# A change to a kernel

A Trainium2 kernel in raw Bass. Each change is traced through the code before it is run; then its result is given, and at the end why.

## The inputs

The reference program's inputs, by name, type and shape:

~~~text
x: float32 [8, 256, 512]
ctx_2048: float32 [8, 256, 512]
g_xattn: float32 [1]
g_ffn: float32 [1]
L0_xattn_time_decay: float32 [512]
L0_xattn_time_first: float32 [512]
L0_ffn_Wg: float32 [512, 4]
L0_ffn_bg: float32 [4]
L0_ffn_W1: float32 [4, 512, 2048]
L0_ffn_W2: float32 [4, 2048, 512]
~~~

## The kernel

This version passes the check below. Parts that the changes do not touch are left out, as marked.

~~~python
from contextlib import ExitStack
import math
import numpy as np
import concourse.bass as bass
from concourse import mybir
P = 128
BATCH, SEQ, D = 8, 256, 512
N = BATCH * SEQ
E, H, TOPK = 4, 2048, 2
CAP = N // E
TT = N // P
CT = D // P
HT = H // P
ST = CAP // P
SPT = SEQ // P
GROUPS = (1, 2, 2, 2, 1)
NG = len(GROUPS)
FIRST = tuple(SPT * sum(GROUPS[:g]) for g in range(NG + 1))
UNITS = NG * CT
UN = 2 * SEQ
RING = 8
SHIFT = 7.5
# ... lines 23 to 29 left out
EPS = 1e-5
# ... lines 31 to 42 left out
C_ID, C_TRI, C_GRP, C_IOTA, C_TOK, C_RESET, C_ONE, C_LANE = 0, 128, 256, 384, 512, 528, 656, 664
C_ALL = C_LANE + ROUNDS
# ... lines 45 to 48 left out
def tiles_of(g):
    return range(FIRST[g], FIRST[g + 1])
def runs(a, b):
    cuts = [a] + [t for t in range(a + 1, b) if t % RING == 0] + [b]
# ... lines 53 to 66 stand in the diff
    g = step // CT - 1
    if g < 0:
        return []
    k = step % CT
    tiles = tiles_of(g)
    return [tiles[k]] if k < len(tiles) else []
def constant_table():
    t = np.zeros((P, C_ALL), np.float32)
    t[:, C_ID:C_ID + P] = np.eye(P)
    t[:, C_TRI:C_TRI + P] = np.triu(np.ones((P, P)), 1)
    t[:, C_GRP:C_GRP + P] = np.kron(np.ones((Q, Q)), np.kron(np.eye(E), np.ones((LANES, LANES))))
    t[:, C_ONE:C_ONE + LANES] = np.tile(np.eye(LANES), (P // LANES, 1))
    t[:, C_IOTA:C_IOTA + P] = np.arange(P)
    t[:, C_TOK:C_TOK + TT] = np.arange(TT)[None] * P + np.arange(P)[:, None]
# ... lines 81 to 84 left out
def program(nc, x, ctx_in, w1, w2, scalars, consts, out):
    xn2_table = nc.dram_tensor("xn2_table", (N, D), F32, kind="Internal").ap()
# ... lines 87 to 94 left out
    with stack:
        def sb(name, shape, dt=F32):
            return stack.enter_context(nc.sbuf_tensor(name, shape, dt))
        def sem(name):
            return stack.enter_context(nc.semaphore(name))
# ... lines 100 to 103 left out
        cst = sb("cst", [P, C_ALL])
        ident = cst[:, C_ID:C_ID + P]
        tri16 = sb("tri16", [P, P], BF16)
        ones16 = sb("ones16", [P, P], BF16)
# ... lines 108 to 116 left out
        eps = sb("eps", [P, 1])
        chan = sb("chan", [P, 7, CT])
        r2_all = sb("r2_all", [P, TT])
# ... lines 120 to 130 left out
        x_sb = rows[:, :].rearrange("p (t d) -> p t d", t=TT)
# ... lines 132 to 144 left out
        num = part(arena, at, (2, UN))
        rden = part(arena, at, (2, UN))
        y_a = part(arena, at, (2, UN))
        x1t = part(arena, at, (2, CT, UN))
        xn2 = part(arena, at, (RING, D))
        state = part(arena, at, (2, 2 * UN + 8))
        lgt = part(arena, at, (UN,))
        burnt = part(arena, at, (2, H // 2), BF16)
# ... lines 153 to 161 left out
        w2_hi = part(arena, at, (HT, D), F16)
        w2_lo = part(arena, at, (HT, D), F16)
        h_hi = part(arena, at, (HT, CAP), F16)
        h_lo = part(arena, at, (HT, CAP), F16)
        tok = part(arena, at, (ST, D))
# ... lines 167 to 169 left out
        y_c = part(arena, at, (2, D))
        assert at[0] <= 23 * 1024
        spent = h_f[:, :, :].rearrange("p a c -> p (a c)").bitcast(BF16).rearrange("p (a c) -> p a c", a=2)
        hot = part(arena, at, (TT, P), F16)
        assert at[0] <= 24 * 1024
        bn1 = sb("bn1", [P, TT, 6])
        mv1 = sb("mv1", [P, TT, 2])
# ... lines 177 to 184 stand in the diff
        bn2 = sb("bn2", [P, TT - EDGE2[NG - 1], 6])
        mv2 = sb("mv2", [P, TT - EDGE2[NG - 1], 2])
        mhalf = sb("mhalf", [P, TT])
        lg = sb("lg", [P, TT, E])
# ... lines 189 to 201 left out
        group16 = sb("group16", [P, P], F16)
# ... lines 203 to 210 left out
        vals = sb("vals", [P, E, TT, 4], F16)
        rest = sb("rest", [P, E, TT])
# ... lines 213 to 231 left out
        s_cst = sem("constants_landed")
# ... lines 233 to 239 left out
        s_x = [sem(f"x_landed_{k}") for k in range(FIRST[2] // 2 + SPT // 2 + NG - 2)]
        s_c0 = [sem(f"ctx_landed_tile_{k}") for k in range(SPT)]
        s_c = [sem(f"ctx_landed_{k}") for k in range(NG + 1)]
        s_x1st = [sem(f"x1_stored_{g}") for g in range(NG)]
        s_xn2st = [sem(f"xn2_stored_{g}") for g in range(NG)]
# ... lines 245 to 247 left out
        setup_d = sem("setup_dve")
        setup_a = sem("setup_act")
        setup_p = sem("setup_pe")
        s_zero = sem("decay_cleared")
        s_decay = sem("decay_ready")
# ... lines 253 to 258 stand in the diff
        s_ek = sem("ek_rows_ready")
        s_m = sem("m_rows_ready")
        s_kv = sem("m_and_ek_transposed")
# ... lines 262 to 265 left out
        s_num = sem("num_ready")
        s_ln = sem("ln_done")
        s_r = sem("rden_ready")
        s_y = sem("y_ready")
        s_x1t = sem("x1t_ready")
# ... lines 271 to 275 left out
        s_neg2 = sem("neg2_done")
        s_sq2 = sem("squares_summed")
        s_bn2 = sem("bn2_done")
# ... lines 279 to 285 stand in the diff
        b_rsum = sem("softmax_sum_ready")
        b_wide = sem("wide_probs_ready")
        b_lanes = sem("lanes_filled")
# ... lines 289 to 337 left out
        def hold(eng, name):
            eng.sem_inc(passed[name], 1)
# ... lines 340 to 342 left out
        def piece_of(t):
            return t if t < SPT else t // 2 + 1 if t < FIRST[2] else FIRST[2] // 2 + group_of(t) - 1
# ... lines 345 to 350 left out
        def length(u):
            return GROUPS[u // CT] * SEQ
# ... lines 353 to 356 left out
        def _(sp):
            def rows_of(v, first, last):
                return v[:, first:last, :]
            for t in range(SPT):
                sp.dma_start(x_sb[:, t:t + 1, :], rows_of(x_v, t, t + 1)).then_inc(s_x[piece_of(t)], 16)
            sp.dma_start(cst[:, 0:C_TRI], consts[:, 0:C_TRI]).then_inc(s_id, 16)
            sp.wait_ge(s_x[piece_of(SPT - 1)], 16)
            for t in range(FIRST[1], FIRST[2], 2):
                sp.dma_start(x_sb[:, t:t + 2, :], rows_of(x_v, t, t + 2)).then_inc(s_x[piece_of(t)], 16)
            a, b = FIRST[1], FIRST[2]
            sp.dma_start(c_sb[:, a:b, :], rows_of(c_v, a, b)).then_inc(s_c[1], 16)
            sp.dma_start(cst[:, C_TRI:], consts[:, C_TRI:]).then_inc(s_cst, 16)
            a, b = FIRST[2], FIRST[3]
            sp.dma_start(x_sb[:, a:b, :], rows_of(x_v, a, b)).then_inc(s_x[piece_of(a)], 16)
            sp.dma_start(c_sb[:, a:RING, :], rows_of(c_v, a, RING)).then_inc(s_c[2], 16)
            for g in range(3, NG):
                a, b = FIRST[g], FIRST[g + 1]
                sp.dma_start(x_sb[:, a:b, :], rows_of(x_v, a, b)).then_inc(s_x[piece_of(a)], 16)
            start(sp, s_w1, s_w2)
            sp.wait_ge(s_m, FIRST[3] - RING)
            sp.dma_start(c_sb[:, 0:FIRST[3] - RING, :], rows_of(c_v, RING, FIRST[3])).then_inc(s_c[3], 16)
            sp.wait_ge(s_m, FIRST[4] - RING)
            sp.dma_start(c_sb[:, FIRST[3] - RING:FIRST[4] - RING, :], rows_of(c_v, FIRST[3], FIRST[4])).then_inc(s_c[4], 16)
            sp.dma_start(w1_raw[:, :, :], w1_v[:, 0]).then_inc(s_w1, 16)
            sp.wait_ge(s_m, FIRST[5] - RING)
            sp.dma_start(c_sb[:, FIRST[4] - RING:FIRST[5] - RING, :], rows_of(c_v, FIRST[4], FIRST[5])).then_inc(s_c[5], 16)
            def store_x1(g):
                a, b = FIRST[g], FIRST[g + 1]
                sp.wait_ge(s_x1, b)
# ... lines 386 to 392 stand in the diff
                for g in groups:
                    sp.wait_ge(s_x1st[g], 16)
                a, b = k * HT // CT, (k + 1) * HT // CT
                sp.dma_start(w2_raw[:, a:b, :], w2_v[:, 0, a:b, :]).then_inc(s_w2q[k], 16)
            for g in range(NG - 2):
# ... lines 398 to 400 left out
            store_x1(NG - 2)
            store_x1(NG - 1)
            first_w2(1, (2,))
            store_xn2(NG - 2)
            store_xn2(NG - 1)
            first_w2(2, (3,))
            first_w2(3, (4,))
            with sp.Fori(1, E) as e:
                sp.wait_ge(c_w1hi, START + e * CT)
                sp.wait_ge(c_w1lo, START + e * CT)
                sp.dma_start(w1_raw[:, :, :], w1_v[:, bass.ds(e, 1)].rearrange("p a k h -> p (a k) h")).then_inc(s_w1, 16)
                sp.wait_ge(c_w2hi, START + e * HT)
                sp.wait_ge(c_w2lo, START + e * HT)
                sp.dma_start(w2_raw[:, :, :], w2_v[:, bass.ds(e, 1)].rearrange("p a t d -> p (a t) d")).then_inc(s_w2, 16)
        @block.tensor
        def _(pe):
            start(pe, b_prefix, c_tokt, c_h, c_y)
            def kv(u):
                g, ct = u // CT, u % CT
                if u >= 2:
                    pe.wait_ge(s_den if GROUPS[g] > 1 else s_num, u - 1)
                for i, t in enumerate(tiles_of(g)):
                    if ct == 0:
                        pe.wait_ge(s_ek, t + 1)
                    nc.tensor.transpose(pair(u, length(u) + i * P, length(u) + (i + 1) * P), ek[:, t % RING, ct * P:(ct + 1) * P], ident)
                if u >= 2:
                    pe.wait_ge(s_num, u - 1)
# ... lines 428 to 432 left out
            def xt(u):
                g, ct = u // CT, u % CT
                if u >= 1:
                    pe.wait_ge(s_x1t, u)
# ... lines 437 to 439 left out
            def residual_rows(t):
                g = group_of(t)
                part_t = slice((t - FIRST[g]) * P, (t - FIRST[g] + 1) * P)
                pe.wait_ge(s_x1t, CT * (g + 1))
                if 2 <= t < FIRST[NG - 1]:
                    pe.wait_ge(s_x1, t - 1)
                for k in range(CT):
                    last = nc.tensor.transpose(ps[:, PR[t], k * P:(k + 1) * P], x1t[:, g % 2, k, part_t], ident)
                last.then_inc(s_row, 1)
            def router(u):
                g, ct, q = u // CT, u % CT, u // CT % (NG - 1)
                cols = slice(0, length(u)) if g < NG - 1 else slice(UN - length(u), UN)
                pe.wait_ge(s_x1t, u + 1)
                if u == 0:
                    pe.wait_ge(setup_d, 6)
                if u == COPY_AT:
                    pe.wait_ge(s_ltc, 1)
                nc.tensor.matmul(ps[32 * q:32 * q + E, PL, cols], wg_c[:, ct, :], x1t[:, g % 2, ct, 0:length(u)],
# ... lines 458 to 467 left out
            pe.wait_ge(setup_d, 2)
            for k in range(CT):
                last = nc.tensor.matmul(ps[:, PL, 0:E], ones32[:, :], wg_raw[:, k, :], start=k == 0, stop=k == CT - 1)
            last.then_inc(setup_p, 1)
# ... lines 472 to 482 stand in the diff
                residual_rows(t)
            router(UNITS - 1)
            router_rows(1)
            def top_everywhere(count, m, bank):
                pe.wait_ge(c_wtop, START + count)
                nc.tensor.transpose(ps[:, bank, 0:P], wtop[:, m:m + 1].to_broadcast([P, P]), ident).then_inc(c_topt, 1)
            for i in range(TT // Q):
                if i % (TT // Q // 2) == 0:
                    pe.wait_ge(b_wide, i // (TT // Q // 2) + 1)
                last = nc.tensor.transpose(ps[:, 0, i * P:(i + 1) * P], prob_x[:, i, :], ident)
            last.then_inc(b_lanes, 1)
# ... lines 494 to 500 stand in the diff
            pe.wait_ge(b_flags, START + 2)
            f = flags[:, :, :, :].rearrange("p a e t -> p (a e t)")
            nc.tensor.matmul(ps[:, PF, 0:2 * E * TT], tri16[:, :], f, start=True, stop=True).then_inc(b_prefix, 1)
            nc.tensor.matmul(ps[:, PG, 0:2 * E * TT], ones16[:, :], f, start=True, stop=True).then_inc(b_prefix, 1)
# ... lines 505 to 509 left out
            def next_list(e):
                for t in range(TT):
                    if t % (TT // 2) == 0:
                        pe.wait_ge(b_hot, e * 2 + t // (TT // 2) + 3)
                    some = put[:, e + 1, t, :] if isinstance(e, int) else \
                        put[:, bass.ds(e + 1, 1), t, :].rearrange("p a c -> p (a c)")
                    last = nc.tensor.matmul(ps[:, PI, 0:ST * 4], hot[:, t, :], some,
# ... lines 517 to 618 left out
        def _(act):
# ... lines 620 to 626 left out
            def first_scale(t):
                act.wait_ge(s_mv1, t + 1)
                nc.scalar.activation(var1[:, t:t + 1], mv1[:, t, 1:2], ACT.Ln, bias=eps[:, :]).then_inc(s_lnv, 1)
                act.wait_ge(s_lnv, t + 1)
                nc.scalar.activation(r1[:, t:t + 1], var1[:, t:t + 1], ACT.Exp, scale=-0.5).then_inc(s_r0, 1)
            def set_decay(k, part):
                act.wait_ge(s_zero, k + 1)
                v = decay[:, k, part * UN:(part + 1) * UN].rearrange("p (b s) -> p b s", s=SEQ)[:, :, 1:SEQ]
                nc.scalar.activation(v, v, ACT.Identity, bias=chan[:, 1, k:k + 1]).then_inc(s_decay, 1)
            def exp_rows(t):
                if t < SPT:
                    act.wait_ge(s_nb0, t + 1)
                    act.wait_ge(s_r0, t + 1)
                else:
                    act.wait_ge(s_nb, 2 * max(g for g in range(len(EDGE1)) if EDGE1[g] <= t))
                if t >= RING:
                    act.wait_ge(s_kv, CT * (group_of(t - RING) + 1))
                nc.scalar.activation(ek[:, t % RING, :], x_sb[:, t, :], ACT.Exp,
                                     bias=nb1[:, t:t + 1], scale=r1[:, t:t + 1]).then_inc(s_ek, 1)
            act.wait_ge(s_eps, 1)
            first_scale(0)
            nc.scalar.activation(chan[:, 0, :], td[:, 0, :], ACT.Exp).then_inc(setup_a, 1)
            exp_rows(0)
            act.wait_ge(setup_a, 2)
            nc.scalar.activation(chan[:, 1, :], chan[:, 0, :], ACT.Exp, scale=-1.0).then_inc(setup_a, 1)
            first_scale(1)
            act.wait_ge(setup_d, 4)
            nc.scalar.activation(chan[:, 3, :], chan[:, 2, :], ACT.Exp, scale=-1.0).then_inc(setup_a, 1)
            nc.scalar.activation(chan[:, 5, :], chan[:, 4, :], ACT.Exp).then_inc(setup_a, 1)
# ... lines 656 to 660 left out
            def take_rows(t):
                act.wait_ge(s_row, t + 1)
                if t >= FIRST[NG - 1]:
                    act.wait_ge(s_bn2, t - EDGE2[NG - 1] + 1)
                nc.scalar.activation(x_sb[:, t, :], ps[:, PR[t], :], ACT.Copy, accum_out=sum2[:, t:t + 1]).then_inc(s_x1, 1)
            def sum_squares(t):
                act.wait_ge(s_x1, t + 1)
                nc.scalar.activation(neg2[:, t:t + 1], sum2[:, t:t + 1], ACT.Copy, scale=-1.0 / D).then_inc(s_neg2, 1)
# ... lines 669 to 674 stand in the diff
                if u >= 2:
                    act.wait_ge(s_y, u - 1)
                nc.scalar.activation(rden[:, u % 2, cols], den[:, u % 2, cols], ACT.Ln,
                                     scale=chan[:, 5, u % CT:u % CT + 1]).then_inc(s_ln, 1)
                act.wait_ge(s_ln, u + 1)
                nc.scalar.activation(rden[:, u % 2, cols], rden[:, u % 2, cols], ACT.Exp, scale=-1.0).then_inc(s_r, 1)
            def router_copy(part):
# ... lines 682 to 689 stand in the diff
                                     scale=1.0 / H, accum_out=wmax[:, 0, j:j + 1]).then_inc(c_w1sum, 1)
            for u in range(UNITS):
                one_over_den(u)
                if u in (2, 3):
                    set_decay(2 * u - CT, 1)
                    set_decay(2 * u - CT + 1, 1)
                for t in ROWS_IN.get(u, ()):
                    exp_rows(t)
# ... lines 698 to 711 stand in the diff
            nc.scalar.activation(pex[:, :, :], pex[:, :, :], ACT.Exp).then_inc(b_exp, 1)
            for j in range(len(SUMS) + 1, 2 * CT):
                w1_half_row(j)
            def w1_high(e):
                act.wait_ge(c_down, START + 2 * e + 1)
                for k in range(CT):
                    nc.scalar.activation(w1_hi[:, k, :], w1_raw[:, k, :], ACT.Copy, scale=down[:, 0:1]).then_inc(c_w1hi, 1)
            def w1_magnitudes(e):
                act.wait_ge(s_w1, START + (e + 1) * 16)
                act.wait_ge(c_hlo, START + e * HT)
                for k in range(CT):
                    act.wait_ge(c_w1sum, START + 2 * CT + (e - 1) * CT + max(k - 1, 0))
                    nc.scalar.activation(spent[:, k % 2, :], w1_raw[:, k, :], ACT.Abs, scale=1.0 / H,
                                         accum_out=wmax[:, 0, k:k + 1]).then_inc(c_w1sum, 1)
            def w2_magnitudes(e, parts=range(CT)):
# ... lines 727 to 729 left out
                for k in parts:
                    if isinstance(e, int) and e == 0:
                        act.wait_ge(s_w2q[k], 16)
                    some = w2_raw[:, k * HT // CT:(k + 1) * HT // CT, :].rearrange("p a b -> p (a b)")
                    act.wait_ge(c_w2sum, START + e * CT + max(k - 1, 0))
                    nc.scalar.activation(spent[:, k % 2, :], some, ACT.Abs, scale=1.0 / (HT * D // CT),
                                         accum_out=wmax[:, 1, k:k + 1]).then_inc(c_w2sum, 1)
# ... lines 737 to 740 left out
            def gelu_and_w2(e):
                act.wait_ge(c_down, START + 2 * e + 2)
                act.wait_ge(c_y, START + e * ST)
                hold(act, "act")
                with act.Fori(0, HT // HB) as g:
                    for q in range(HB):
                        at = g * HB + q
                        nc.scalar.activation(w2_hi[:, bass.ds(at, 1), :].rearrange("p a d -> p (a d)"),
                                             w2_raw[:, bass.ds(at, 1), :].rearrange("p a d -> p (a d)"),
                                             ACT.Copy, scale=down[:, 1:2]).then_inc(c_w2hi, 1)
                        act.wait_ge(c_h, START + e * HT + at + 1)
                        act.wait_ge(c_hlo, START + e * HT + g * HB + q - HB + 1)
# ... lines 753 to 758 stand in the diff
            w1_high(0)
            w2_magnitudes(0, (2, 3))
            for n in range(CT):
# ... lines 762 to 773 left out
        def _(pool):
            start(pool, c_wall)
            nc.gpsimd.memset(mhalf[:, :], -0.5).then_inc(s_mhalf, 1)
            pool.wait_ge(s_mhalf, 1)
            nc.gpsimd.tensor_scalar(var2[:, :], mhalf[:, :], 1.0, None, ALU.add).then_inc(s_mhalf, 1)
# ... lines 779 to 793 stand in the diff
                elif t < RING:
                    pool.wait_ge(s_c[2], 16)
                else:
                    pool.wait_ge(s_c[group_of(t) + 1 if t >= FIRST[3] else 3], 16)
                pool.wait_ge(s_ek, t + 1)
                if t == SPT:
                    pool.wait_ge(s_m, SPT)
                hold(pool, "pool")
                nc.gpsimd.tensor_tensor(mv[:, t % RING, :], ek[:, t % RING, :], c_sb[:, t % RING, :], ALU.mult).then_inc(s_m, 1)
            def quotient(u):
                cols = slice(0, length(u))
                pool.wait_ge(s_r, u + 1)
                pool.wait_ge(s_num, u + 1)
                if u >= 2:
                    pool.wait_ge(s_x1t, u - 1)
# ... lines 809 to 830 stand in the diff
                hold(pool, "pool")
                nc.gpsimd.tensor_scalar(xn2[:, t % RING, :], x_sb[:, t, :], neg2[:, t:t + 1], r2_all[:, t:t + 1],
                                        ALU.add, ALU.mult).then_inc(s_xn2, 1)
# ... lines 834 to 840 stand in the diff
                    m_rows(t)
# ... lines 842 to 850 stand in the diff
                hold(pool, "pool")
                nc.gpsimd.partition_all_reduce(wall[:, m:m + 1], wtop[:, m:m + 1], P, RMAX).then_inc(c_wall, 1)
            def gather(e):
                pool.wait_ge(b_taken, 2 * e + 1)
                hold(pool, "pool")
# ... lines 856 to 859 left out
            def scatter(e, tiles):
                for s in tiles:
                    pool.wait_ge(c_yout, START + e * ST + s + 1)
                    hold(pool, "pool")
                    nc.gpsimd.indirect_dma_start(out_rows, bass.IndirectOffsetOnAxis(ap=idx[:, e, s:s + 1], axis=0),
                                                 y_c[:, s % 2, :], None,
                                                 bounds_check=N - 1, compute_op=ALU.add).then_inc(c_add[s % 2], 16)
# ... lines 867 to 875 stand in the diff
            nc.gpsimd.memset(none[:, :], 0).then_inc(c_zero, 1)
            pool.wait_ge(c_zero, 1)
            nc.gpsimd.indirect_dma_start(tok[:, 0, :], None, xn2_table, bass.IndirectOffsetOnAxis(ap=none[:, 0:1], axis=0),
# ... lines 879 to 881 left out
            nc.gpsimd.partition_all_reduce(wfirst[:, :], r2_all[:, 0:2], P, RMAX).then_inc(c_first, 1)
# ... lines 883 to 894 left out
        def _(dve):
            nc.vector.memset(eps[:, :], EPS).then_inc(s_eps, 1)
            nc.vector.memset(ones32[:, :], 1.0 / D).then_inc(setup_d, 1)
            nc.vector.memset(ps[:, PL, :], 0.0).then_inc(setup_d, 1)
            def moments(t):
                dve.wait_ge(s_x[piece_of(t)], 16)
                nc.vector.bn_stats(bn1[:, t, :], x_sb[:, t, :]).then_inc(s_bn1, 1)
            def gather_moments(t):
                dve.wait_ge(s_bn1, t + 1)
                nc.vector.bn_aggr(mv1[:, t, :], bn1[:, t, :]).then_inc(s_mv1, 1)
# ... lines 905 to 912 stand in the diff
                                             0.0, ALU.mult, ALU.add).then_inc(s_scan, 1)
            def set_starts(u):
                size = 2 * length(u)
                dve.wait_ge(s_scan, u + 1)
                nc.vector.tensor_copy(starts(state[:, u % 2, 0:size], u), starts(pair(u, 0, size), u)).then_inc(s_fix, 1)
            def sums(u):
                n, size, c = u % 2, length(u), chan[:, 3, u % CT:u % CT + 1]
# ... lines 920 to 922 left out
                nc.vector.scalar_tensor_tensor(den[:, n, 0:size], state[:, n, size:2 * size], c, pair(u, size, 2 * size),
                                               ALU.mult, ALU.add).then_inc(s_den, 1)
                if u >= 2:
                    dve.wait_ge(s_y, u - 1)
                nc.vector.scalar_tensor_tensor(num[:, n, 0:size], state[:, n, 0:size], c, pair(u, 0, size),
                                               ALU.mult, ALU.add).then_inc(s_num, 1)
            def residual(u):
                g, ct, size = u // CT, u % CT, length(u)
                dve.wait_ge(s_y, u + 1)
                dve.wait_ge(s_xt, u + 1)
                if g >= 2:
                    dve.wait_ge(s_row, FIRST[g - 1])
                    dve.wait_ge(s_lgu, CT * (g - 1))
                nc.vector.scalar_tensor_tensor(x1t[:, g % 2, ct, 0:size], y_a[:, u % 2, 0:size], chan[:, 6, ct:ct + 1],
                                               ps[:, PX, 0:size], ALU.mult, ALU.add).then_inc(s_x1t, 1)
            def clear_decay(k):
                nc.vector.memset(decay[:, k, :], 0.0).then_inc(s_zero, 1)
            def first_shift(t):
                dve.wait_ge(s_neg0, t + 1)
                dve.wait_ge(s_r0, t + 1)
                nc.vector.tensor_scalar(nb1[:, t:t + 1], r1[:, t:t + 1], neg2[:, t:t + 1], -SHIFT, ALU.mult, ALU.add).then_inc(s_nb0, 1)
            def negated_mean(t):
                dve.wait_ge(s_mv1, t + 1)
                nc.vector.tensor_scalar(neg2[:, t:t + 1], mv1[:, t, 0:1], -1.0, None, ALU.mult).then_inc(s_neg0, 1)
            def first_m_rows(t):
                dve.wait_ge(s_c0[t], 16)
                dve.wait_ge(s_ek, t + 1)
                nc.vector.tensor_tensor(mv[:, t, :], ek[:, t, :], c_sb[:, t, :], ALU.mult).then_inc(s_m, 1)
# ... lines 951 to 956 left out
            nc.vector.tensor_scalar(chan[:, 2, :], td[:, 1, :], U_LEAST, None, ALU.max).then_inc(setup_d, 1)
            dve.wait_ge(setup_d, 3)
            nc.vector.tensor_scalar(chan[:, 4, :], chan[:, 2, :], 0.0, SHIFT, ALU.min, ALU.add).then_inc(setup_d, 1)
# ... lines 960 to 970 left out
            nc.vector.tensor_scalar(chan[:, 6, :], chan[:, 5, :], tgate[:, 0:1], None, ALU.mult).then_inc(setup_d, 1)
            for u in range(UNITS):
                scan(u)
                for t in STATS.get(u, ()):
                    moments(t)
                set_starts(u)
                for t in STATS.get(u, ()):
                    gather_moments(t)
                sums(u)
                if u > 0:
                    residual(u - 1)
                if u == 0:
                    dve.wait_ge(setup_p, 1)
                    nc.vector.tensor_copy(wg_mean[:, :], ps[:, PL, 0:E]).then_inc(setup_p, 1)
# ... lines 985 to 1001 stand in the diff
                ins.then_inc(b_dve, 1)
                dve.wait_ge(b_dve, steps[0])
            def over_experts(ap):
# ... lines 1005 to 1019 stand in the diff
            step(nc.vector.tensor_tensor(lg[:, inner:TT, :], routed[:, 0, edge:CT],
                                         r2_all[:, inner:TT].unsqueeze(2).to_broadcast([P, SPT, E]), ALU.mult))
            step(nc.vector.tensor_tensor(lg[:, :, :], lg[:, :, :], bg_b.unsqueeze(1).to_broadcast([P, TT, E]), ALU.add))
            step(nc.vector.tensor_reduce(lmax[:, :], lg[:, :, :], AX.X, ALU.max))
            nc.vector.tensor_tensor(pex[:, :, :], lg[:, :, :], over_experts(lmax[:, :]), ALU.subtract).then_inc(b_shift, 1)
            mine = lg[:, :, :].unsqueeze(3).to_broadcast([P, TT, E, E])
            theirs = lg[:, :, :].unsqueeze(2).to_broadcast([P, TT, E, E])
            b4 = beats[:, :, :].rearrange("p t (e j) -> p t e j", e=E)
            step(nc.vector.tensor_tensor(b4, theirs, mine, ALU.is_gt))
            for i in range(1, E):
                nc.vector.tensor_tensor(b4[:, :, i, 0:i], lg[:, :, 0:i], lg[:, :, i:i + 1].to_broadcast([P, TT, i]),
# ... lines 1031 to 1033 left out
            step(nc.vector.tensor_reduce(rank[:, :, :], b4, AX.X, ALU.add))
            dve.wait_ge(b_exp, 1)
            step(nc.vector.scalar_tensor_tensor(pex[:, :, :], rank[:, :, :], float(TOPK), pex[:, :, :], ALU.is_lt, ALU.mult))
            step(nc.vector.tensor_reduce(psum_r[:, :], pex[:, :, :], AX.X, ALU.add))
            nc.vector.reciprocal(psum_r[:, :], psum_r[:, :]).then_inc(b_rsum, 1)
            dve.wait_ge(b_rsum, 1)
            for n in range(2):
                half = slice(n * TT // 2, (n + 1) * TT // 2)
                nc.vector.tensor_tensor(prob_x[:, n * TT // Q // 2:(n + 1) * TT // Q // 2, :]
                                        .rearrange("p i (q e l) -> p (i q) e l", q=Q, e=E),
                                        pex[:, half, :].unsqueeze(3).to_broadcast([P, TT // 2, E, LANES]),
                                        psum_r[:, half].unsqueeze(2).unsqueeze(3).to_broadcast([P, TT // 2, E, LANES]),
                                        ALU.mult).then_inc(b_wide, 1)
            prob_e = prob[:, :, :].rearrange("p t e -> p e t")
# ... lines 1048 to 1054 left out
            def bounded_power(count, m):
                dve.wait_ge(c_wpow, START + count)
                nc.vector.tensor_scalar(wpow[:, m:m + 1], wpow[:, m:m + 1], 2.0 ** -100, 0.125, ALU.max, ALU.mult).then_inc(c_wpow2, 1)
# ... lines 1058 to 1061 left out
            def h_scales(n):
                dve.wait_ge(c_wpow2, START + 2 * n + 1)
                nc.vector.tensor_scalar(h_up[:, :], wpow[:, 0:1], H_LESS, None, ALU.mult).then_inc(c_hsc, 1)
                dve.wait_ge(c_hsc, START + 2 * n + 1)
                nc.vector.reciprocal(h_down[:, :], h_up[:, :]).then_inc(c_hsc, 1)
                dve.wait_ge(c_hsc, START + 2 * n + 2)
            def power_scale(count, m):
                power_of(count, m)
                bounded_power(count, m)
# ... lines 1071 to 1100 stand in the diff
                if r == 0:
                    bound = cst[:, C_LANE:C_LANE + 1]
                else:
                    dve.wait_ge(b_cand, r)
                    bound = cand[:, 0:1].bitcast(F32)
                nc.vector.tensor_scalar(scratch, spread, bound, None, ALU.is_ge, ALU.add, accum_out=cnt[:, 0:1]).then_inc(b_cnt, 1)
# ... lines 1107 to 1114 left out
                nc.vector.tensor_scalar(spot[:, :], cst[:, C_ONE:C_ONE + LANES], cnt[:, 0:1], None, ALU.mult).then_inc(b_spot, 1)
                between(r)
                dve.wait_ge(b_lane_n, r + 1)
                nc.vector.tensor_scalar(reached[:, :], ps[:, PC, 0:LANES], float(CAP), None, ALU.is_ge, ALU.add,
                                        accum_out=steps_up[:, 0:1]).then_inc(b_reached, 1)
                dve.wait_ge(b_reached, r + 1)
                nc.vector.tensor_scalar(digit[:, 0:1], steps_up[:, 0:1], -1.0, float(1 << shift(r)), ALU.add, ALU.mult).then_inc(b_digit, 1)
# ... lines 1122 to 1124 left out
                elif r < ROUNDS - 1:
# ... lines 1126 to 1130 left out
            thr_b = ps[:, PW, 0:E * LANES].rearrange("p (e l) -> p e l", e=E)[:, :, 0:1].to_broadcast([P, E, TT])
            nc.vector.tensor_tensor(flags[:, 0], prob_e, thr_b, ALU.is_gt).then_inc(b_flags, 1)
            nc.vector.tensor_tensor(flags[:, 1], prob_e, thr_b, ALU.is_equal).then_inc(b_flags, 1)
# ... lines 1134 to 1161 left out
            def take_list(e):
# ... lines 1163 to 1167 left out
                nc.vector.scalar_tensor_tensor(kept[:, 1, :], kept[:, 0, :], 1.0 / 2048, lists[:, :, 2], ALU.mult, ALU.add).then_inc(b_p, 1)
                dve.wait_ge(b_p, e * 2 + 2)
                nc.vector.scalar_tensor_tensor(plist[:, e, :], kept[:, 1, :], 1.0 / 2048, lists[:, :, 1], ALU.mult, ALU.add).then_inc(b_taken, 1)
# ... lines 1171 to 1176 left out
            def w1_low(e, parts):
                dve.wait_ge(c_w1hi, START + (e + 1) * CT)
                for q in parts:
                    some = slice(q * CAP, (q + 1) * CAP)
                    nc.vector.scalar_tensor_tensor(w1_lo[:, :, some], w1_raw[:, :, some], down[:, 0:1], w1_hi[:, :, some],
                                                   ALU.mult, ALU.subtract).then_inc(c_w1lo, 1)
            def token_low(done, blocks, bank=PT * 2):
                for k in blocks:
                    dve.wait_ge(c_tokhi, START + done * CT + k + 1)
                    nc.vector.tensor_tensor(tok_lo[:, k, :], ps[:, bank[k], :], tok_hi[:, k, :], ALU.subtract).then_inc(c_toklo, 1)
            def halves_of_h_and_w2(e, first, last):
                hold(dve, "dve")
                with dve.Fori(first, last) as g:
                    for q in range(HB):
                        at = g * HB + q
                        one = bass.ds(at, 1)
# ... lines 1193 to 1195 left out
                        nc.vector.scalar_tensor_tensor(row(w2_lo), row(w2_raw), down[:, 1:2], row(w2_hi),
                                                       ALU.mult, ALU.subtract).then_inc(c_w2lo, 1)
                        dve.wait_ge(c_gelu, START + e * HT + at + 1)
                        nc.vector.tensor_scalar(row(h_hi), h_f[:, q, :], h_down[:, 0:1], None, ALU.mult).then_inc(c_hhi, 1)
                        dve.wait_ge(c_hhi, START + e * HT + at + 1)
                        nc.vector.scalar_tensor_tensor(row(h_lo), h_f[:, q, :], h_down[:, 0:1], row(h_hi),
                                                       ALU.mult, ALU.subtract).then_inc(c_hlo, 1)
# ... lines 1203 to 1219 left out
            for n in range(CT):
                dve.wait_ge(c_tokhi, START + n + 1)
                there = half_pair(n)[1]
# ... lines 1223 to 1275 left out
~~~

## The check

Each version is built for the chip and then run in the instruction-level simulator with its race detector on. The run must end, and the outputs must be finite and agree with the reference within bounds. A version can fail by a data race, a semaphore race, a deadlock, NaN or inf, wrong values, a read of memory that it has not written, or a refusal by the build. The simulator fills memory that was never written with NaN and refuses most reads of bytes that still belong to an earlier tile. The race detector takes semaphore waits and drains, with what follows from them, as order. Queue order serves between TensorE's matmuls and transposes, except in the row-tile case below; on another engine it does not order a compute instruction's write after an earlier compute instruction's read, whatever the distance. It also counts as data races, when nothing orders them, two engines on one PSUM bank and 32-partition quadrant, reads included; two matmuls from different row tiles of one tiling mode into one bank and quadrant; and two Pool instructions in which different Q7 cores both read or both write the same 16 partitions, the cores being counted from each operand's start partition. A wait on an engine's compute instruction covers its earlier compute instructions. Most reads of SBUF or PSUM bytes last written under another tensor's name are refused, padding included.

## Change 1, to the kernel above

~~~diff
--- before.py
+++ after.py
@@ -53,14 +53,16 @@
     return list(zip(cuts[:-1], cuts[1:]))
 def group_of(tile):
     return max(g for g in range(NG) if FIRST[g] <= tile)
-STATS = {0: (2, 3), 1: (4, 5), 2: (6, 7), 3: (8, 9), 4: (10, 11), 5: (12, 13), 8: (14,), 9: (15,)}
-EDGE1 = (0, 2, 4, 6, 10, 14, 16)
-SCALES1 = {0: 1, 1: 2, 3: 3, 5: 4, 9: 5}
+STATS = {0: (2, 3), 1: (4, 5), 2: (6, 7), 3: (8, 9), 4: (10, 11)}
+STATS_A = {4: 12, 7: 13, 8: 14, 10: 15}
+FROM_A = min(STATS_A.values())
+EDGE1 = (0, 2, 4, 6, 10, FROM_A, 14, 16)
+SCALES1 = {0: 1, 1: 2, 3: 3, 5: 4, 8: 5, 11: 6}
 ROWS_IN = {0: (2, 3), 1: (4, 5), 3: (6,), 4: (7,), 5: (8, 9), 6: (10,), 7: (11,), 8: (12,), 9: (13,),
            12: (14,), 13: (15,)}
 SCALES2 = {7: 0, 13: 1, 17: 2}
 NORMS2 = {8: (0,), 9: (1,), 14: (2,), 15: (3,), 16: (4,), 17: (5,), 18: (6,), 19: (7,)}
-SUMS = (10, 11, 14, 15)
+SUMS = (11, 14, 15)
 EDGE2 = (0, 2, 6, 10, 13, 16)
 COPY_AT = CT * (NG - 1)
 def rows_out(step):
@@ -177,8 +179,12 @@
         var1 = sb("var1", [P, TT])
         r1 = sb("r1", [P, TT])
         nb1 = sb("nb1", [P, TT])
+        sum1 = sb("sum1", [P, TT - FROM_A])
+        neg1 = sb("neg1", [P, TT - FROM_A])
+        sq1 = sb("sq1", [P, TT - FROM_A])
         sum2 = sb("sum2", [P, TT])
         neg2 = sb("neg2", [P, TT])
+        nb2 = sb("nb2", [P, TT])
         sq2 = sb("sq2", [P, TT])
         var2 = sb("var2", [P, TT])
         square = sb("square", [P, D], BF16)
@@ -253,6 +259,9 @@
         s_mhalf = sem("mhalf_ready")
         s_bn1 = sem("bn1_done")
         s_mv1 = sem("moments1_ready")
+        s_sum1 = sem("sums1_ready")
+        s_neg1 = sem("means1_negated")
+        s_sq1 = sem("squares1_summed")
         s_var1 = sem("var1_done")
         s_r1 = sem("r1_ready")
         s_nb = sem("shift1_ready")
@@ -279,7 +288,12 @@
         s_mv2 = sem("moments2_ready")
         s_var2 = sem("var2_done")
         s_r2 = sem("r2_ready")
+        s_lnv2 = sem("last_logarithms_ready")
+        s_r2last = sem("last_r2_ready")
+        s_neg2p = sem("last_means_negated")
         s_xn2 = sem("xn2_ready")
+        s_nb2 = sem("last_shifts_ready")
+        s_xn2a = sem("last_xn2_ready")
         b_dve = sem("stage_b_dve")
         b_exp = sem("exp_done")
         b_shift = sem("shifted_ready")
@@ -386,7 +400,9 @@
                 sp.dma_start(out_v[:, a:b, :], x_sb[:, a:b, :]).then_inc(s_x1st[g], 16)
             def store_xn2(g):
                 a, b = FIRST[g], FIRST[g + 1]
-                sp.wait_ge(s_xn2, b)
+                sp.wait_ge(s_xn2, min(b, EDGE2[NG - 2]))
+                if b > EDGE2[NG - 2]:
+                    sp.wait_ge(s_xn2a, b - EDGE2[NG - 2])
                 for i, j in runs(a, b):
                     sp.dma_start(xn2_v[:, i:j, :], xn2[:, i % RING:i % RING + j - i, :]).then_inc(s_xn2st[g], 16)
             def first_w2(k, groups):
@@ -472,11 +488,14 @@
             for u in range(UNITS):
                 if u + 2 < UNITS:
                     kv(u + 2)
+                if u == UNITS - 1:
+                    residual_rows(TT - SPT - 1)
                 xt(u)
                 if u > 0:
                     router(u - 1)
                 for t in rows_out(u):
-                    residual_rows(t)
+                    if u < UNITS - 1:
+                        residual_rows(t)
                 if u == COPY_AT + 2:
                     router_rows(0)
             for t in tiles_of(NG - 1):
@@ -494,7 +513,7 @@
             for r in range(ROUNDS):
                 pe.wait_ge(b_spot, r + 1)
                 nc.tensor.matmul(ps[:, PC, 0:LANES], group16[:, :], spot[:, :], start=True, stop=True).then_inc(b_lane_n, 1)
-                if r == 0:
+                if r == 1:
                     top_everywhere(1, 0, PW)
             pe.wait_ge(b_thr, 1)
             nc.tensor.transpose(ps[:, PW, 0:P], base[:, 0:1].bitcast(F32).to_broadcast([P, P]), ident).then_inc(b_thrall, 1)
@@ -669,6 +688,18 @@
                 act.wait_ge(s_neg2, t + 1)
                 nc.scalar.activation(square[:, :], x_sb[:, t, :], ACT.Square, bias=neg2[:, t:t + 1],
                                      accum_out=sq2[:, t:t + 1]).then_inc(s_sq2, 1)
+            def sums_of_rows(t):
+                i = t - FROM_A
+                one = slice(i, i + 1)
+                act.wait_ge(s_x[piece_of(t)], 16)
+                if i > 0:
+                    act.wait_ge(s_sq1, i)
+                nc.scalar.activation(burnt[:, 0, 0:D], x_sb[:, t, :], ACT.Copy, accum_out=sum1[:, one]).then_inc(s_sum1, 1)
+                act.wait_ge(s_sum1, i + 1)
+                nc.scalar.activation(neg1[:, one], sum1[:, one], ACT.Copy, scale=-1.0 / D).then_inc(s_neg1, 1)
+                act.wait_ge(s_neg1, i + 1)
+                nc.scalar.activation(burnt[:, 0, 0:D], x_sb[:, t, :], ACT.Square, bias=neg1[:, one],
+                                     accum_out=sq1[:, one]).then_inc(s_sq1, 1)
             def one_over_den(u):
                 cols = slice(0, length(u))
                 act.wait_ge(s_den, u + 1)
@@ -682,8 +713,19 @@
                 act.wait_ge(s_lgu, COPY_AT if part == 0 else UNITS)
                 some = slice(part * UN // 2, (part + 1) * UN // 2)
                 nc.scalar.copy(lgt[:, some], ps[:, PL, some]).then_inc(s_ltc, 1)
+            def last_roots():
+                summed, stated = slice(EDGE2[NG - 2], EDGE2[NG - 1]), slice(EDGE2[NG - 1], TT)
+                some = slice(EDGE2[NG - 2], TT)
+                act.wait_ge(s_sq2, EDGE2[NG - 1])
+                nc.scalar.activation(var2[:, summed], sq2[:, summed], ACT.Ln, bias=eps[:, :], scale=1.0 / D).then_inc(s_lnv2, 1)
+                act.wait_ge(s_mv2, TT - EDGE2[NG - 1])
+                nc.scalar.activation(var2[:, stated], mv2[:, :, 1], ACT.Ln, bias=eps[:, :]).then_inc(s_lnv2, 1)
+                act.wait_ge(s_lnv2, 2)
+                nc.scalar.activation(r2_all[:, some], var2[:, some], ACT.Exp, scale=-0.5).then_inc(s_r2last, 1)
             def w1_half_row(j):
                 act.wait_ge(s_w1, START + 16)
+                if j == 0:
+                    act.wait_ge(s_sq1, TT - FROM_A)
                 if j >= 2:
                     act.wait_ge(c_w1sum, START + j - 1)
                 nc.scalar.activation(burnt[:, j % 2, :], w1_raw[:, j // 2, j % 2 * (H // 2):(j % 2 + 1) * (H // 2)], ACT.Abs,
@@ -698,14 +740,20 @@
                 if u > 0:
                     for t in rows_out(u - 1):
                         take_rows(t)
-                        sum_squares(t)
+                        if u < UNITS - 2:
+                            sum_squares(t)
+                if u in STATS_A:
+                    sums_of_rows(STATS_A[u])
                 if u in SUMS:
                     w1_half_row(SUMS.index(u))
                 if u == COPY_AT:
                     router_copy(0)
             take_rows(TT - 3)
+            sum_squares(TT - 5)
+            sum_squares(TT - 4)
+            router_copy(1)
+            last_roots()
             take_rows(TT - 2)
-            router_copy(1)
             take_rows(TT - 1)
             w1_half_row(len(SUMS))
             act.wait_ge(b_shift, 1)
@@ -753,6 +801,14 @@
                         nc.scalar.activation(h_f[:, q, :], ps[:, PH[q], :], ACT.Gelu,
                                              scale=up[:, 0:1]).then_inc(c_gelu, 1)
             nc.scalar.preload_act_table(ACT.Gelu)
+            def last_norm2(t):
+                g = group_of(t - RING)
+                act.wait_ge(s_xn2st[g], 16 * len(runs(FIRST[g], FIRST[g + 1])))
+                act.wait_ge(s_nb2, 1)
+                nc.scalar.activation(xn2[:, t % RING, :], x_sb[:, t, :], ACT.Identity, bias=nb2[:, t:t + 1],
+                                     scale=r2_all[:, t:t + 1]).then_inc(s_xn2a, 1)
+            for t in range(EDGE2[NG - 2], TT):
+                last_norm2(t)
             act.wait_ge(s_kv, UNITS)
             act.wait_ge(s_m, TT)
             w2_magnitudes(0, (0, 1))
@@ -779,15 +835,24 @@
             pool.wait_ge(s_mhalf, 2)
             def scales1(g):
                 some = slice(EDGE1[g], EDGE1[g + 1])
-                pool.wait_ge(s_mv1, EDGE1[g + 1])
-                hold(pool, "pool")
-                nc.gpsimd.tensor_scalar(var1[:, some], mv1[:, some, 1], EPS, None, ALU.add).then_inc(s_var1, 1)
+                by_act = EDGE1[g] >= FROM_A
+                there = slice(EDGE1[g] - FROM_A, EDGE1[g + 1] - FROM_A)
+                if by_act:
+                    pool.wait_ge(s_sq1, EDGE1[g + 1] - FROM_A)
+                    hold(pool, "pool")
+                    nc.gpsimd.tensor_scalar(var1[:, some], sq1[:, there], 1.0 / D, EPS, ALU.mult, ALU.add).then_inc(s_var1, 1)
+                else:
+                    pool.wait_ge(s_mv1, EDGE1[g + 1])
+                    hold(pool, "pool")
+                    nc.gpsimd.tensor_scalar(var1[:, some], mv1[:, some, 1], EPS, None, ALU.add).then_inc(s_var1, 1)
                 pool.wait_ge(s_var1, g)
                 nc.gpsimd.tensor_tensor(r1[:, some], var1[:, some], mhalf[:, some], ALU.pow).then_inc(s_r1, 1)
                 pool.wait_ge(s_r1, g)
-                nc.gpsimd.tensor_tensor(nb1[:, some], mv1[:, some, 0], r1[:, some], ALU.mult).then_inc(s_nb, 1)
+                mean = neg1[:, there] if by_act else mv1[:, some, 0]
+                nc.gpsimd.tensor_tensor(nb1[:, some], mean, r1[:, some], ALU.mult).then_inc(s_nb, 1)
                 pool.wait_ge(s_nb, 2 * g - 1)
-                nc.gpsimd.tensor_scalar(nb1[:, some], nb1[:, some], -1.0, -SHIFT, ALU.mult, ALU.add).then_inc(s_nb, 1)
+                nc.gpsimd.tensor_scalar(nb1[:, some], nb1[:, some], 1.0 if by_act else -1.0, -SHIFT,
+                                        ALU.mult, ALU.add).then_inc(s_nb, 1)
             def m_rows(t):
                 if t < FIRST[2]:
                     pool.wait_ge(s_c[1], 16)
@@ -809,22 +874,21 @@
                 nc.gpsimd.tensor_tensor(y_a[:, u % 2, cols], num[:, u % 2, cols], rden[:, u % 2, cols], ALU.mult).then_inc(s_y, 1)
             def scales2(g):
                 some = slice(EDGE2[g], EDGE2[g + 1])
-                if g < NG - 1:
-                    pool.wait_ge(s_sq2, EDGE2[g + 1])
-                    hold(pool, "pool")
-                    nc.gpsimd.tensor_scalar(var2[:, some], sq2[:, some], 1.0 / D, EPS, ALU.mult, ALU.add).then_inc(s_var2, 1)
-                else:
-                    pool.wait_ge(s_mv2, EDGE2[g + 1] - EDGE2[g])
-                    hold(pool, "pool")
-                    nc.gpsimd.tensor_scalar(var2[:, some], mv2[:, :, 1], EPS, None, ALU.add).then_inc(s_var2, 1)
+                pool.wait_ge(s_sq2, EDGE2[g + 1])
+                hold(pool, "pool")
+                nc.gpsimd.tensor_scalar(var2[:, some], sq2[:, some], 1.0 / D, EPS, ALU.mult, ALU.add).then_inc(s_var2, 1)
                 pool.wait_ge(s_var2, g + 1)
                 nc.gpsimd.tensor_tensor(r2_all[:, some], var2[:, some], mhalf[:, some], ALU.pow).then_inc(s_r2, 1)
-                if g == NG - 1:
-                    nc.gpsimd.tensor_scalar(neg2[:, some], mv2[:, :, 0], -1.0, None, ALU.mult).then_inc(s_neg2, 1)
+            def last_means():
+                pool.wait_ge(s_mv2, TT - EDGE2[NG - 1])
+                hold(pool, "pool")
+                nc.gpsimd.tensor_scalar(neg2[:, EDGE2[NG - 1]:TT], mv2[:, :, 0], -1.0, None, ALU.mult).then_inc(s_neg2p, 1)
+                some = slice(EDGE2[NG - 2], TT)
+                pool.wait_ge(s_neg2p, 1)
+                pool.wait_ge(s_r2last, 1)
+                nc.gpsimd.tensor_tensor(nb2[:, some], neg2[:, some], r2_all[:, some], ALU.mult).then_inc(s_nb2, 1)
             def norm2(t):
                 pool.wait_ge(s_r2, max(g for g in range(NG) if EDGE2[g] <= t) + 1)
-                if t >= EDGE2[NG - 1]:
-                    pool.wait_ge(s_neg2, EDGE2[NG - 1] + 1)
                 if t >= RING:
                     g = group_of(t - RING)
                     pool.wait_ge(s_xn2st[g], 16 * len(runs(FIRST[g], FIRST[g + 1])))
@@ -834,7 +898,8 @@
             for u in range(UNITS):
                 if u in SCALES1:
                     scales1(SCALES1[u])
-                quotient(u)
+                if u < UNITS - 1:
+                    quotient(u)
                 if u in SCALES2:
                     scales2(SCALES2[u])
                 for t in ROWS_IN.get(u, ()):
@@ -842,9 +907,8 @@
                 for t in NORMS2.get(u, ()):
                     norm2(t)
             norm2(8)
-            scales2(NG - 2)
             norm2(9)
-            scales2(NG - 1)
+            last_means()
             def share_top(count, m):
                 pool.wait_ge(c_wtop, START + count)
                 pool.wait_ge(c_wpow, START + count - 1)
@@ -867,9 +931,6 @@
             def added(e):
                 for n in range(2):
                     pool.wait_ge(c_add[n], (e + 1) * 16 * ST // 2)
-            pool.wait_ge(b_wide, 2)
-            for t in range(10, TT):
-                norm2(t)
             for g in range(NG):
                 pool.wait_ge(s_xn2st[g], 16 * len(runs(FIRST[g], FIRST[g + 1])))
                 pool.wait_ge(s_x1st[g], 16)
@@ -905,8 +966,8 @@
             def scan(u):
                 size = 2 * length(u)
                 dve.wait_ge(s_kv, u + 1)
-                if u < CT or u == CT:
-                    dve.wait_ge(s_decay, u + 1 if u < CT else 2 * CT)
+                if u < 2 * CT:
+                    dve.wait_ge(s_decay, u + 1)
                 if u >= 2:
                     dve.wait_ge(s_num, u - 1)
                 nc.vector.tensor_tensor_scan(state[:, u % 2, 1:size + 1], decay[:, u % CT, 0:size], pair(u, 0, size),
@@ -985,17 +1046,38 @@
                     dve.wait_ge(setup_p, 2)
                     nc.vector.tensor_tensor(wg_c[:, :, :], wg_raw[:, :, :], wg_mean[:, :].unsqueeze(1).to_broadcast([P, CT, E]),
                                             ALU.subtract).then_inc(setup_d, 1)
-            residual(UNITS - 1)
-            for i, t in enumerate(range(EDGE2[NG - 1], TT)):
+            def last_quotient():
+                u = UNITS - 1
+                dve.wait_ge(s_r, u + 1)
+                dve.wait_ge(s_num, u + 1)
+                dve.wait_ge(s_x1t, u - 1)
+                some = slice(0, length(u))
+                nc.vector.tensor_tensor(y_a[:, u % 2, some], num[:, u % 2, some], rden[:, u % 2, some], ALU.mult).then_inc(s_y, 1)
+            def last_stats(t):
+                i = t - EDGE2[NG - 1]
                 if t < FIRST[NG - 1]:
                     dve.wait_ge(s_x1, t + 1)
                     nc.vector.bn_stats(bn2[:, i, :], x_sb[:, t, :]).then_inc(s_bn2, 1)
                 else:
                     dve.wait_ge(s_row, t + 1)
                     nc.vector.bn_stats(bn2[:, i, :], ps[:, PR[t], :]).then_inc(s_bn2, 1)
-            for i in range(TT - EDGE2[NG - 1]):
+            def last_moments(t):
+                i = t - EDGE2[NG - 1]
                 dve.wait_ge(s_bn2, i + 1)
                 nc.vector.bn_aggr(mv2[:, i, :], bn2[:, i, :]).then_inc(s_mv2, 1)
+            nc.vector.memset(ones16[:, :], 1.0).then_inc(setup_d, 1)
+            dve.wait_ge(s_cst, 16)
+            nc.vector.tensor_copy(tri16[:, :], cst[:, C_TRI:C_TRI + P]).then_inc(setup_d, 1)
+            nc.vector.tensor_copy(group16[:, :], cst[:, C_GRP:C_GRP + P]).then_inc(setup_d, 1)
+            nc.vector.tensor_copy(vals[:, :, :, 0], cst[:, C_TOK:C_TOK + TT].unsqueeze(1).to_broadcast([P, E, TT]))
+            last_quotient()
+            residual(UNITS - 1)
+            last_stats(TT - 3)
+            last_stats(TT - 2)
+            last_moments(TT - 3)
+            last_stats(TT - 1)
+            last_moments(TT - 2)
+            last_moments(TT - 1)
             steps = [0]
             def step(ins, of=1):
                 steps[0] += of
@@ -1005,15 +1087,12 @@
                 return ap.unsqueeze(2).to_broadcast([P, TT, E])
             routed = ps[:, PT_L, :].rearrange("p (b q r) -> p q b r", b=CT, q=NG - 1)[:, :, :, 0:E]
             inner, edge = TT - SPT, CT - SPT
-            nc.vector.memset(ones16[:, :], 1.0).then_inc(setup_d, 1)
-            dve.wait_ge(s_cst, 16)
-            nc.vector.tensor_copy(tri16[:, :], cst[:, C_TRI:C_TRI + P]).then_inc(setup_d, 1)
-            nc.vector.tensor_copy(group16[:, :], cst[:, C_GRP:C_GRP + P]).then_inc(setup_d, 1)
             dve.wait_ge(s_ltt, 2)
             dve.wait_ge(s_r2, 1)
             step(nc.vector.tensor_tensor(lg[:, 0:SPT, :], routed[:, 0, 0:SPT],
                                          r2_all[:, 0:SPT].unsqueeze(2).to_broadcast([P, SPT, E]), ALU.mult))
-            dve.wait_ge(s_r2, NG)
+            dve.wait_ge(s_r2, NG - 2)
+            dve.wait_ge(s_r2last, 1)
             step(nc.vector.tensor_tensor(lg[:, SPT:inner, :].rearrange("p (q b) e -> p q b e", b=CT), routed[:, 1:NG - 1],
                                          r2_all[:, SPT:inner].rearrange("p (q b) -> p q b", b=CT).unsqueeze(3)
                                          .to_broadcast([P, NG - 2, CT, E]), ALU.mult))
@@ -1071,30 +1150,31 @@
                 scales_of(count, m)
                 dve.wait_ge(c_down, START + count)
             def between(r):
-                if r == 0:
+                if r == 1:
                     dve.wait_ge(c_w1sum, START + 2 * CT)
                     nc.vector.tensor_reduce(wtop[:, 0:1], wmax[:, 0, :], AX.X, ALU.max).then_inc(c_wtop, 1)
-                elif r == 1:
+                elif r == 2:
                     widest(1, 0, PW)
-                elif r == 2:
+                elif r == 3:
                     power_of(1, 0)
-                elif r == 3:
+                elif r == 4:
                     bounded_power(1, 0)
-                elif r == 4:
+                elif r == 5:
                     scales_of(1, 0)
-                elif r == 5:
+                elif r == 0:
+                    step(nc.vector.tensor_tensor(rest[:, :, :], prob_e, vals[:, :, :, 1], ALU.subtract))
+                elif r == 6:
+                    step(nc.vector.tensor_scalar(rest[:, :, :], rest[:, :, :], 2048.0, None, ALU.mult))
+                elif r == 7:
                     step(nc.vector.tensor_copy(vals[:, :, :, 2], rest[:, :, :]))
-                elif r == 6:
+                elif r == 8:
                     step(nc.vector.tensor_tensor(rest[:, :, :], rest[:, :, :], vals[:, :, :, 2], ALU.subtract))
-                elif r == 7:
+                elif r == 9:
                     step(nc.vector.tensor_scalar(vals[:, :, :, 3], rest[:, :, :], 2048.0, None, ALU.mult))
             def lane(r):
                 return cst[:, C_LANE + r:C_LANE + r + 1].bitcast(I32)
-            nc.vector.tensor_copy(vals[:, :, :, 0], cst[:, C_TOK:C_TOK + TT].unsqueeze(1).to_broadcast([P, E, TT]))
             step(nc.vector.tensor_tensor(prob[:, :, :], pex[:, :, :], over_experts(psum_r[:, :]), ALU.mult))
             step(nc.vector.tensor_copy(vals[:, :, :, 1], prob_e))
-            step(nc.vector.tensor_tensor(rest[:, :, :], prob_e, vals[:, :, :, 1], ALU.subtract))
-            step(nc.vector.tensor_scalar(rest[:, :, :], rest[:, :, :], 2048.0, None, ALU.mult))
             dve.wait_ge(b_lanes, 1)
             spread = ps[:, 0, :]
             for r in range(ROUNDS):
~~~

### Trace

1. The hunks in order.
 - Tables: `STATS` stops at tile 11, `STATS_A` gives ACT tiles 12 to 15, `EDGE1=(0,2,4,6,10,12,14,16)`, `SCALES1` gains entry 6, `SUMS=(11,14,15)`.
 - New SBUF `sum1, neg1, sq1, nb2` and eight semaphores.
 - SP: `store_xn2` waits on `s_xn2` and `s_xn2a`.
 - PE: `residual_rows(13)` moves ahead of `xt(19)`; `top_everywhere` moves to r == 1.
 - ACT: `sums_of_rows`, `last_roots`, a new tail order, `last_norm2`.
 - Pool: `scales1` has an ACT branch; `quotient(19)`, two `scales2` calls, six `norm2` calls and the `b_wide` wait go; `last_means` is new.
 - DVE: finer `s_decay` waits, `last_quotient`, interleaved statistics, constants moved earlier, new waits before `lg`, reordered `between`.

2. First-norm statistics. With FROM_A = 12, ACT runs tile 12 at u=4, 13 at u=7, 14 at u=8, 15 at u=10. Pool `scales1(5)` at u=8 waits `s_sq1` 2 and `scales1(6)` at u=11 waits 4; both are supplied by earlier ACT trips. `exp_rows(12)` needs `s_nb` 10 and `exp_rows(14)` needs 12, with two increments per group. `scales1(4)` waits `s_mv1` 12, exactly the DVE count. The mean is already negated, so the factor 1.0 gives -mean*r1 - SHIFT. `neg1` precedes `sq1` on ACT, so the wait covers it.

3. Can `burnt[:, 0, 0:D]` be written twice unordered? Copy is followed by waits on `s_sum1` and `s_neg1` before Square; the next tile waits `s_sq1, i`; `w1_half_row(0)` at u=11 waits `s_sq1` 4. The x tile is waited through `piece_of(12)=5`, inside the list of 7. `take_rows` later overwrites x_sb 12 to 15 on ACT, and that `s_sq1` 4 wait also orders this write after the reads. Closed.

4. Decay. `scan(4)` now needs `s_decay` 5. Part 1 of k=0,1 is set at ACT u=2 and of k=2,3 at u=3, giving 5 to 8 in k order. Scans 4 to 7 wait 5 to 8 for their own k. Group 0 reads only columns 0:512, which is part 0. No gap appears.

5. PE reorder. `residual_rows(13)` waits `s_x1t` 16 and `s_x1` 12. Tile 11 is taken at ACT u=18, which needs `s_den` 19; `kv(18)` was issued at PE u=16. Nothing in that chain needs `xt(19)`. The bank reuse keeps its own `s_x1` wait. `rows_out(19)` is exactly tile 13, so it is neither lost nor doubled.

6. The last quotient on DVE. It waits `s_r` 20, `s_num` 20 and `s_x1t` 18, so the last reader of `y_a[:,1]`, residual(17), is done. Could the DVE increment of `s_y` satisfy a wait meant for Pool? DVE passed `s_y` 19 in `residual(18)` before it, so all nineteen Pool increments have landed and number 20 is unique. The ACT wait in `one_over_den(19)` is for 18 and precedes `s_r` 20.

7. Tail cycle. ACT: take_rows(13), sum_squares(11), (12), `router_copy(1)`, `last_roots`, take_rows(14), (15). `last_roots` waits `s_sq2` 13: tiles 0 to 10 come from the loop (u=17 takes tile 10), then 11 and 12. It waits `s_mv2` 3, which needs DVE stats of 13 (`s_x1` 14, already given) and of 14, 15 (`s_row` 15, 16). PE supplies those after `s_x1t` 20 with no need of take_rows(14). `router_copy(1)` needs router(19), which also follows `s_x1t` 20. take_rows(14) and (15) wait `s_bn2` 2 and 3, after DVE has read each bank, so the two readers do not meet there. No cycle.

8. Second-norm scales. `last_roots` writes r2_all 10 to 15 after `s_lnv2` 2. `last_means` writes neg2 13 to 15, waits `s_neg2p` and `s_r2last`, and multiplies into nb2; ACT's neg2 10 to 12 precede `s_r2last`. The `lg` product waits `s_r2` 3 and `s_r2last`, covering 0 to 9 and 10 to 15. Identity with bias -mean*r2 and scale r2 is the same norm. The ACT write into var2 10 to 15 follows Pool's initial fill, because ACT has waited on many later Pool `s_y` increments.

9. `last_norm2(15)` reads x_sb written by take_rows(15) on the same engine. Per the Trainium skill's VectorE page, same-engine read-after-write needs a wait (its measurement includes ScalarE), and `s_nb2` does not cover it, since take_rows follows last_roots. However `w1_half_row(5)` waits `c_w1sum` START+4, which includes j=3, issued after take_rows(15). Closed by that wait. Ring slots: tiles 10 to 13 wait the store of group 1 (tiles 2 to 5), and 14, 15 wait both runs of group 2. SP stores group 2 after Pool's ten `norm2`, before it needs any `s_xn2a`.

10. SP: store_xn2(3) waits `s_xn2` 10 and `s_xn2a` 4; store_xn2(4) waits 6. `first_w2(2)` and `first_w2(3)` follow, so if w2_raw shares rows with x_sb, the reads are finished.

11. DVE rounds. `rest` is formed in between(0) after the prob and vals[1] steps, scaled in 6, used in 7, 8, 9. C_LANE - C_ONE = 8 lanes, three bits a round, and a probability's bit pattern is below 2^30, which points to ten rounds; r=9 is then reached. ROUNDS itself is in a left-out line. `wtop` is produced in DVE r=1 after `b_spot` 2, PE transposes in its r=1, and `widest` follows in r=2. The eight half rows are 3 + 1 + 4. No cycle.

12. The removed `pool.wait_ge(b_wide, 2)` also stood before Pool's gather into `tok`. The new chain is s_xn2st[4], `s_xn2a` 6, ACT, `b_shift`. That orders DVE through `lg`, not through beats or prob_x. Would tok share bytes with those? PE's later reads of prob_x were not covered by `b_wide` either. Where beats lies is in left-out lines, so no fault is shown.

13. The moved constants: `vals[:, :, :, 0]` follows `s_cst` 16, and its readers come after later DVE steps. Every new ACT, Pool or DVE operand is SBUF, apart from DVE and ACT PSUM reads as before. The additions are about 112 bytes per partition.

14. Forecast: no fault follows from the printed lines. The riskiest new access is the ACT read of x_sb in `last_norm2`, closed by the `c_w1sum` wait. The remaining doubt is the arena layout behind the removed `b_wide` wait.

Verdict before the run: it passes the check (chance of passing: 82 in 100).

### Result

The version passed the check. It also gave the right result on a Trainium2 chip.

## Why change 1 passed

A near version failed with a semaphore race:

~~~text
SemaphoreRace: Pool (I-3530) increments semaphore 170:neg2_done from 13 to 14 and is not ordered after Activation (I-2932)'s wait for it >= 12, which can be met by Activation (I-2930) (incremented it to 12) and also by this update: on hardware the wait may pass after either.
~~~

From that version to this one:

~~~diff
--- before.py
+++ after.py
@@ -291,4 +291,5 @@
         s_lnv2 = sem("last_logarithms_ready")
         s_r2last = sem("last_r2_ready")
+        s_neg2p = sem("last_means_negated")
         s_xn2 = sem("xn2_ready")
         s_nb2 = sem("last_shifts_ready")
@@ -882,7 +883,7 @@
                 pool.wait_ge(s_mv2, TT - EDGE2[NG - 1])
                 hold(pool, "pool")
-                nc.gpsimd.tensor_scalar(neg2[:, EDGE2[NG - 1]:TT], mv2[:, :, 0], -1.0, None, ALU.mult).then_inc(s_neg2, 1)
+                nc.gpsimd.tensor_scalar(neg2[:, EDGE2[NG - 1]:TT], mv2[:, :, 0], -1.0, None, ALU.mult).then_inc(s_neg2p, 1)
                 some = slice(EDGE2[NG - 2], TT)
-                pool.wait_ge(s_neg2, EDGE2[NG - 1] + 1)
+                pool.wait_ge(s_neg2p, 1)
                 pool.wait_ge(s_r2last, 1)
                 nc.gpsimd.tensor_tensor(nb2[:, some], neg2[:, some], r2_all[:, some], ALU.mult).then_inc(s_nb2, 1)
~~~

The easiest break is `last_means` on Pool. It negates the means of tiles 13 to 15, while ACT's `sum_squares(11)` and `sum_squares(12)` still wait for `s_neg2` to reach 12 and 13.

The old Pool code ran `scales2(NG - 2)` first. Its `pool.wait_ge(s_sq2, EDGE2[g + 1])`, 13 there, put Pool's `s_neg2` increment after those ACT waits. The change removes that call from Pool. What remains before the increment is `pool.wait_ge(s_mv2, TT - EDGE2[NG - 1])`, a count of 3. DVE can reach it once `take_rows(13)` has given `s_x1` 14 and PE has given `s_row` 16. Neither needs the two `sum_squares` calls, which ACT issues after `take_rows(TT - 3)`.

The near version kept `.then_inc(s_neg2, 1)` there. Its message names Pool's increment, 13 to 14 in that run, as unordered after ACT's wait for at least 12. Pool's increment could have stood in for ACT's own, letting Square read `neg2` too early. The message gives the deciding rule: an increment able to meet another engine's wait must be ordered after that wait or after the increments that the wait counted.

Here `.then_inc(s_neg2p, 1)` and `pool.wait_ge(s_neg2p, 1)` leave ACT the only incrementer of `s_neg2`. The values stay covered: `s_r2last` follows `s_sq2` 13, hence ACT's neg2 10 to 12.

The trace in hindsight. The forecast was right, but no step asked why Pool's means need their own semaphore. Step 8 traced `s_neg2p` and the order of the neg2 data, yet never tested whether a Pool increment could meet ACT's `s_neg2` waits. Step 6 asked exactly that about `s_y` and closed it correctly. Step 14 named the x_sb read in `last_norm2` as riskiest; the near version broke elsewhere.

Step 11 rested on a guess for `ROUNDS`, and step 12 on the left-out arena layout. The pass shows no fault found by the checker behind either doubt, and the correct chip output agrees with that for the run made.

To carry over. When a change removes a wait from an engine that also increments a semaphore another engine waits on, check that each such increment is still ordered after the other engine's earlier waits or after the increments that those waits counted, or goes to a semaphore of its own.
